# A change to a kernel

A Trainium2 kernel in Tile for eight cores. Each change is traced through the code before it is run; then its result is given, and at the end why.

## The inputs

From the reference program:

~~~python
kernel_name = 'mk_adj_ffn_d2_adj_r2_4f2064'
~~~

The reference program's inputs, by name, type and shape, before any split over the cores:

~~~text
x: bfloat16 [2048, 512]
adj: bfloat16 [2048, 2048]
L0_gnn_W_seq: bfloat16 [512, 512]
L0_gnn_a1: bfloat16 [32]
L0_gnn_a2: bfloat16 [32]
L0_gnn_W_out: bfloat16 [512, 512]
L0_gnn_b_out: bfloat16 [512]
L0_ffn_gate_w: bfloat16 [512, 8]
L0_ffn_w_gate: bfloat16 [8, 512, 384]
L0_ffn_w_up: bfloat16 [8, 512, 384]
L0_ffn_w_down: bfloat16 [8, 384, 512]
L1_ffn_Wr: bfloat16 [512, 8]
L1_ffn_br: bfloat16 [8]
L1_ffn_W1: bfloat16 [8, 512, 2048]
L1_ffn_b1: bfloat16 [8, 2048]
L1_ffn_W2: bfloat16 [8, 2048, 512]
L1_ffn_b2: bfloat16 [8, 512]
~~~

## The kernel

This version passes the check below. Parts that the changes do not touch are left out, as marked.

~~~python
from contextlib import ExitStack
import numpy as np
import ml_dtypes
import concourse.bass as bass
import concourse.tile as tile
from concourse import mybir
from concourse.kernels.custom_comms.mesh import (
    tile_mesh_allgather_device,
    tile_mesh_alltoall_device,
)
F32 = mybir.dt.float32
BF16 = mybir.dt.bfloat16
FP16 = mybir.dt.float16
I32 = mybir.dt.int32
U32 = mybir.dt.uint32
AF = mybir.ActivationFunctionType
OP = mybir.AluOpType
AX = mybir.AxisListType
PSUM = bass.MemoryType.PSUM
DRAM = bass.MemoryType.DRAM
GROUPS = [list(range(8))]
N, D, H, DH = 2048, 512, 16, 32
E, I0, HID, CAP = 8, 384, 2048, 512
EPS = 1e-5
VW = 528
NACT = 12
ALL = ("core_a", "core_b", "hbm")
def input_shard_spec():
    return {
        "x": (ALL, None),
        "L1_ffn_W1": (ALL, None, None),
        "L1_ffn_b1": (ALL, None),
        "L1_ffn_W2": (ALL, None, None),
        "L1_ffn_b2": (ALL, None),
    }
def _consts():
    p = np.arange(128)
    cols = {}
    cols["ident"] = np.eye(128)
    cols["two"] = 2 * np.eye(128)
    cols["tri"] = (p[:, None] < p[None, :]).astype(np.float32)
    rep = np.zeros((128, 128))
    rep[:32] = (p[None, :] % 32 == np.arange(32)[:, None])
    cols["rep"] = rep
    m = np.zeros((128, 4, 128))
    for cb in range(4):
        for c in range(128):
# ... lines 48 to 50 left out
    md = np.zeros((128, 4))
    for g in range(4):
        for s in range(4):
            h = 2 * (g + 4 * (s // 2)) + s % 2
            md[32 * g + h, s] = 1
            md[32 * g + 16, s] = -1 if h < NACT else 0
    cols["mD"] = md
    ix = np.zeros((128, 16, 3))
    for b in range(16):
        ix[:, b, 0] = 2 * p + b % 2
        ix[:, b, 1] = b // 2
        ix[:, b, 2] = 1
    cols["ix"] = ix.reshape(128, 48)
    cols["ones"] = np.ones((128, 128))
    off, arrs, at = {}, [], 0
    for k, v in cols.items():
# ... lines 67 to 69 left out
    return np.concatenate(arrs, axis=1).astype(ml_dtypes.bfloat16), off
def kernel(tc, ins, outs, dbg=None):
    nc = tc.nc
    out = outs[0]
    pid = nc.partition_id()
# ... lines 75 to 77 left out
    def dump(name, ap, shape=None):
        if dbg is not None:
            shp = [int(s) for s in ap.shape]
            t = nc.dram_tensor("dbg_" + name, shp, ap.dtype)
            nc.sync.dma_start(out=t[:], in_=ap)
            dbg.append("dbg_" + name)
    with (
        tc.sbuf_pool(name="cst", bufs=1) as cst,
        tc.sbuf_pool(name="res", bufs=1) as res,
        tc.sbuf_pool(name="sm", bufs=2) as sm,
        tc.sbuf_pool(name="w0", bufs=1) as w0,
        ExitStack() as late,
        ExitStack() as moe_w,
        tc.tile_pool(name="dr", bufs=1, space=DRAM) as dr,
    ):
        x0 = res.tile([128, 2, D], BF16, name="x0")
        nc.sync.dma_start(out=x0[:], in_=ins["x"][:, :].rearrange("(a p) f -> p a f", p=128))
        a12 = cst.tile([32, 2], BF16, name="a12")
        nc.scalar.dma_start(out=a12[:, 0:1], in_=ins["L0_gnn_a1"][:].rearrange("(d o) -> d o", o=1))
        nc.scalar.dma_start(out=a12[:, 1:2], in_=ins["L0_gnn_a2"][:].rearrange("(d o) -> d o", o=1))
        cp = cst.tile([128, carr.shape[1]], BF16, name="cp")
        nc.scalar.dma_start(out=cp[:], in_=cdram[:, :])
        def C(k):
            o, n = coff[k]
            return cp[:, o : o + n]
        ident = C("ident")
        wseq = w0.tile([128, 4, D], BF16, name="wseq")
        nc.sync.dma_start(out=wseq[:], in_=ins["L0_gnn_W_seq"][:, :].rearrange("(k p) n -> p k n", p=128))
        adjR = w0.tile([128, 2, N], BF16, name="adjR")
        nc.sync.dma_start(out=adjR[:], in_=ins["adj"][bass.ds(pid * 256, 256), :].rearrange("(a p) n -> p a n", p=128))
        wout = w0.tile([128, 4, D], BF16, name="wout")
        bout = cst.tile([1, D], BF16, name="bout")
        adjC = w0.tile([128, 16, 256], BF16, name="adjC")
        gw = cst.tile([128, 4, E], BF16, name="gw")
        wr = cst.tile([128, 4, E], BF16, name="wr")
        br = cst.tile([128, E], BF16, name="br")
        wg, wu, wd = [], [], []
        wm = moe_w.enter_context(tc.sbuf_pool(name="wm", bufs=1, side="right"))
        for e in range(E):
            wg.append(wm.tile([128, 4, I0], BF16, name=f"wg{e}"))
            wu.append(wm.tile([128, 4, I0], BF16, name=f"wu{e}"))
            wd.append(wm.tile([128, 3, D], BF16, name=f"wd{e}"))
        b1r = cst.tile([16, 128], BF16, name="b1r")
        b2b = cst.tile([128, D], BF16, name="b2b")
        ohe = cst.tile([128, E], F32, name="ohe")
        zero = cst.tile([128, 1024], BF16, name="zero")
        part = [dr.tile([N, 256], BF16, name=f"part{hf}") for hf in range(2)]
        gate_ = cst.tile([1, 2], BF16, name="gate_")
        def late_loads(after):
            with tc.manual_schedule(engines={mybir.EngineType.SP}):
                nc.sync.dma_start(out=gate_[:], in_=after)
# ... lines 129 to 146 left out
        mhalf = cst.tile([128, 2], F32, name="mhalf")
        nc.gpsimd.memset(mhalf[:], -0.5)
        nc.vector.memset(zero[:, 0:512], 0.0)
        iota8 = cst.tile([128, 8], F32, name="iota8")
        iotaS = cst.tile([128, 128], FP16, name="iotaS")
        def late_consts():
            nc.gpsimd.memset(zero[:, 512:1024], 0.0)
            nc.gpsimd.iota(iota8[:], pattern=[[1, 8]], base=0, channel_multiplier=0, allow_small_or_imprecise_dtypes=True)
            nc.gpsimd.iota(iotaS[:], pattern=[[1, 128]], base=1, channel_multiplier=0, allow_small_or_imprecise_dtypes=True)
            nc.gpsimd.tensor_scalar(out=xm1[:], in0=x0[:], scalar1=-1.0, scalar2=None, op0=OP.add)
        def send(cc, i, dst, src, **pattern):
            inc = cc.remote_dma_broadcast_einops(dst, src, remote_sem=cc.sems[i], **pattern)
            cc.wait_inc(cc.sems[i], inc, acquire=[dst])
        AG = "R p f -> S p R f"
        class Norm:
            def __init__(self, chunks):
                self.chunks = chunks
                self.st = sm.tile([128, 2, chunks, 6], F32, name=f"ln_st{chunks}")
                self.mv = sm.tile([128, 2, 2], F32, name="ln_mv")
                self.rs = sm.tile([128, 2], F32, name="ln_rs")
            def stats(self, a, c, src):
                nc.vector.bn_stats(out=self.st[:, a, c, :], in_=src)
            def finish(self, a, post=None):
                nc.vector.bn_aggr(out=self.mv[:, a, :], in_=self.st[:, a, :, :].rearrange("p c s -> p (c s)"))
                ve = sm.tile([128, 1], F32, name="ln_ve", bufs=4)
                nc.vector.tensor_scalar(out=ve[:], in0=self.mv[:, a, 1:2], scalar1=EPS, scalar2=None, op0=OP.add)
                nc.gpsimd.tensor_tensor(out=self.rs[:, a : a + 1], in0=ve[:], in1=mhalf[:, 0:1], op=OP.pow)
                if post is not None:
                    nc.gpsimd.tensor_tensor(out=self.rs[:, a : a + 1], in0=self.rs[:, a : a + 1], in1=post, op=OP.mult)
            def apply(self, a, src, dst):
                nc.vector.tensor_scalar(
                    out=dst, in0=src, scalar1=self.mv[:, a, 0:1], scalar2=self.rs[:, a : a + 1], op0=OP.subtract, op1=OP.mult,
                )
        def transpose_rows(src, dst, a, psp, on_act):
            pt = psp.tile([128, 4, 128], BF16, name="tp", bufs=2)
            for k in range(4):
                nc.tensor.transpose(out=pt[:, k, :], in_=src[:, k * 128 : (k + 1) * 128], identity=ident)
            if on_act:
                nc.scalar.copy(out=dst[:, :, a * 128 : (a + 1) * 128], in_=pt[:])
            else:
                nc.vector.tensor_copy(out=dst[:, :, a * 128 : (a + 1) * 128], in_=pt[:])
        def top2(lg, sel, wt):
            v8 = sm.tile([128, 2, 8], F32, name="t2_v")
            ix = sm.tile([128, 2, 8], U32, name="t2_i")
            ixf = sm.tile([128, 2, 2], F32, name="t2_f")
            d = sm.tile([128, 2, 1], F32, name="t2_d")
            g = sm.tile([128, 2, 2], F32, name="t2_g")
            oh = sm.tile([128, 2, 2, 8], F32, name="t2_o")
# ... lines 195 to 207 left out
            if sel is not None:
                nc.vector.tensor_tensor(out=sel, in0=oh[:, :, 0, :], in1=oh[:, :, 1, :], op=OP.add)
            nc.vector.reciprocal(out=g[:, :, 0:1], in_=g[:, :, 0:1])
            nc.vector.tensor_tensor(out=oh[:, :, 1, :], in0=oh[:, :, 1, :], in1=g[:, :, 1:2].to_broadcast([128, 2, 8]), op=OP.mult)
            nc.vector.tensor_tensor(out=oh[:, :, 1, :], in0=oh[:, :, 1, :], in1=oh[:, :, 0, :], op=OP.add)
            nc.vector.tensor_tensor(out=wt, in0=oh[:, :, 1, :], in1=g[:, :, 0:1].to_broadcast([128, 2, 8]), op=OP.mult)
        def warm(psp, n, tag="warm", bufs=1):
            w = psp.tile([128, 512], F32, name=tag, bufs=bufs)
            for _ in range(n):
                nc.tensor.matmul(w[:], lhsT=zero[:, 0:128], rhs=zero[:, 0:512], start=True, stop=True)
        x1 = res.tile([128, 2, D], F32, name="x1")
        x2 = res.tile([128, 2, D], F32, name="x2")
        x3 = res.tile([128, 2, D], F32, name="x3")
        adjT = res.tile([128, 16, 256], BF16, name="adjT")
        dinv = res.tile([128, 2], F32, name="dinv")
        xm1 = x2
        moT = late.enter_context(tc.sbuf_pool(name="moT", bufs=1))
        sym = moT.tile([128, 16, 256], BF16, name="sym")
        late.enter_context(tc.manual_schedule(engines={mybir.EngineType.PE, mybir.EngineType.DVE, mybir.EngineType.Activation, mybir.EngineType.Pool}))
        with tc.sbuf_pool(name="ga", bufs=1) as ga, tc.sbuf_pool(name="gq", bufs=2) as gq:
            Vall = ga.tile([128, 8, 2 * VW], BF16, name="Vall")
            FT = ga.tile([128, 8, 256], BF16, name="FT")
            R = ga.tile([128, 4, 256], BF16, name="R")
            with (
                tc.psum_pool(name="p0", bufs=1) as p0,
                tc.collective(replica_groups=GROUPS, shared_outs=[FT[:], Vall[:]], sems=2) as cc,
            ):
                xn = ga.tile([128, 2, D], BF16, name="xn")
                xnT = ga.tile([128, 4, 256], BF16, name="xnT")
                ln = Norm(1)
                for a in range(2):
                    ln.stats(a, 0, x0[:, a, :])
                    ln.finish(a)
                warm(p0, 12, "sq", 2)
                A1 = ga.tile([128, 4, 128], BF16, name="A1")
                A2 = ga.tile([128, 4, 128], BF16, name="A2")
                mA = C("mA").rearrange("p (k c) -> p k c", k=4)
                mDf = ga.tile([128, 4], F32, name="mDf")
                for a in range(2):
                    ln.apply(a, x0[:, a, :], xn[:, a, :])
                for a in range(2):
                    transpose_rows(xn[:, a, :], xnT, a, p0, a == 1)
                ac = p0.tile([128, 16], F32, name="small", bufs=1)
                nc.tensor.matmul(ac[:, 0:2], lhsT=C("rep")[0:32, :], rhs=a12[:], start=True, stop=True)
                acs = ga.tile([128, 2], F32, name="acs")
                nc.vector.tensor_copy(out=acs[:], in_=ac[:, 0:2])
                nc.vector.tensor_scalar(out=A2[:], in0=mA, scalar1=acs[:, 1:2], scalar2=None, op0=OP.mult)
                nc.vector.tensor_scalar(out=A1[:], in0=mA, scalar1=acs[:, 0:1], scalar2=None, op0=OP.mult)
                nc.vector.tensor_copy(out=mDf[:], in_=C("mD"))
                seqT = ga.tile([128, 4, 256], BF16, name="seqT")
                for cb in range(4):
                    ps = p0.tile([128, 256], F32, name="sT", bufs=2)
# ... lines 260 to 265 left out
                pay = ga.tile([128, 2, VW], BF16, name="pay")
                es = ga.tile([128, 2, H], F32, name="es")
                s2T = p0.tile([128, 256], F32, name="sT", bufs=2)
                for cb in range(4):
                    nc.tensor.matmul(s2T[:], lhsT=A2[:, cb, :], rhs=seqT[:, cb, :], start=(cb == 0), stop=(cb == 3))
                FTo = ga.tile([128, 256], BF16, name="FTo")
                nc.scalar.activation(out=FTo[:], in_=s2T[:], func=AF.Exp, scale=0.8)
                sqs = []
                sq = p0.tile([128, D], F32, name="sq", bufs=2)
# ... lines 275 to 278 left out
                for a in range(2):
                    sl = slice(a * 128, (a + 1) * 128)
                    s2 = p0.tile([128, 16], F32, name="small", bufs=1)
# ... lines 282 to 284 left out
                    if a == 1:
                        sq = p0.tile([128, D], F32, name="sq", bufs=2)
# ... lines 287 to 294 left out
                    nc.vector.tensor_copy(out=v[:, :, 32:33], in_=es[:, a, :].rearrange("p (h o) -> p h o", o=1))
                send(cc, 1, Vall[:], pay[:].rearrange("p a c -> p (a c)"), repeat=AG)
                late_consts()
                late_loads(Vall[0:1, 0, 0:2])
                s1 = p0.tile([128, 256], F32, name="sT", bufs=2)
                for cb in range(4):
                    nc.tensor.matmul(s1[:], lhsT=A1[:, cb, :], rhs=seqT[:, cb, :], start=(cb == 0), stop=(cb == 3))
                EE = ga.tile([128, 256], BF16, name="EE")
                nc.scalar.activation(out=EE[:], in_=s1[:], func=AF.Exp, scale=0.8)
                for q in range(4):
                    nc.vector.tensor_scalar(out=R[:, q, :], in0=EE[:], scalar1=mDf[:, q : q + 1], scalar2=None, op0=OP.mult)
                for q in range(8):
                    pt = p0.tile([128, 4, 128], BF16, name="tp", bufs=2)
                    for bb in range(2):
                        b = q * 2 + bb
                        for a in range(2):
                            nc.tensor.transpose(out=pt[:, 2 * bb + a, :], in_=adjR[:, a, b * 128 : (b + 1) * 128], identity=ident)
                    dst = adjT[:, 2 * q : 2 * q + 2, :].rearrange("p b i -> p (b i)")
                    src = pt[:].rearrange("p k i -> p (k i)")
                    if q % 2:
                        nc.scalar.copy(out=dst, in_=src)
                    else:
                        nc.vector.tensor_copy(out=dst, in_=src)
            Vb = Vall[:].rearrange("p r (a c) -> p (r a) c", a=2)
            FTb = FT[:].rearrange("p r (a c) -> p (r a) c", a=2)
            hid = ga.tile([128, 2, D], BF16, name="hid")
            with (
                tc.psum_pool(name="pa", bufs=1) as pa, tc.psum_pool(name="pz", bufs=2) as pz,
            ):
                accM = [pa.tile([128, 15 * 33], F32, name=f"accM{ib}") for ib in range(2)]
                accC = pa.tile([128, 512], F32, name="accC")
                def acc(ib, h):
                    return accC[:, ib * 33 : ib * 33 + 33] if h == 15 else accM[ib][:, h * 33 : h * 33 + 33]
                def zmm(dst, m, b):
                    g, sl = m % 4, 2 * (m // 4)
                    nc.tensor.matmul(
                        dst, lhsT=FTb[32 * g : 32 * g + 32, b, :],
                        rhs=R[32 * g : 32 * g + 32, sl : sl + 2, :].rearrange("p h i -> p (h i)"), start=True, stop=True,
                    )
                def attn(Q, b, heads):
                    for ib in range(2):
                        for h in heads:
                            nc.tensor.matmul(
                                acc(ib, h), lhsT=Q[:, h, ib * 128 : (ib + 1) * 128], rhs=Vb[:, b, h * 33 : h * 33 + 33],
                                start=False, stop=(b == 15), skip_group_check=True,
                            )
                def plain(b):
                    for ib in range(2):
                        nc.tensor.matmul(
                            accM[ib][:, 0 : NACT * 33], lhsT=adjT[:, b, ib * 128 : (ib + 1) * 128], rhs=Vb[:, b, 0 : NACT * 33],
                            start=False, stop=False, skip_group_check=True,
                        )
                def mul(eng, Q, T, b, t):
                    eng.tensor_tensor(
                        out=Q[:, 4 * t : 4 * t + 4, :], in0=T[:, 4 * t : 4 * t + 4, :],
                        in1=adjT[:, b : b + 1, :].to_broadcast([128, 4, 256]), op=OP.mult,
                    )
# ... lines 352 to 355 left out
                for b in range(17):
                    if b < 16:
                        T = gq.tile([128, NACT, 256], BF16, name="T")
                        Q = gq.tile([128, H, 256], BF16, name="Q")
                    for t in range(3):
                        if b < 16:
                            z = pz.tile([128, 4, 256], F32, name="z")
# ... lines 363 to 365 left out
                            if t != 1:
                                c = t // 2
                                zc = pz.tile([128, 2, 256], F32, name="zc", bufs=1)
                                zmm(zc[:].rearrange("p h i -> p (h i)"), 6 + c, b)
                            nc.scalar.activation(out=T[:, 4 * t : 4 * t + 4, :], in_=z[:], func=AF.Relu)
                            if t == 0:
                                mul(nc.gpsimd, Q, T, b, 0)
                            if t != 1:
                                nc.vector.scalar_tensor_tensor(
                                    out=Q[:, 12 + 2 * c : 14 + 2 * c, :], in0=zc[:], scalar=1.0,
                                    in1=adjT[:, b : b + 1, :].to_broadcast([128, 2, 256]), op0=OP.max, op1=OP.mult,
                                )
                        if t == 0 and prev is not None:
                            mul(nc.vector, prev[0], prev[1], b - 1, 2)
                        if t == 1 and b >= 4:
                            for q in ((b - 4,) if b < 14 else (2 * b - 18, 2 * b - 17)):
                                nc.vector.tensor_tensor(out=sym[:, q, :], in0=adjC[:, q, :], in1=adjT[:, q, :], op=OP.add)
                        if t == 2 and b < 16:
                            mul(nc.vector, Q, T, b, 1)
                        if t == 2 and b in (1, 2):
                            for _ in range(5):
                                nc.tensor.matmul(accC[:, 66:512], lhsT=zero[:, 0:128], rhs=zero[:, 0:446], start=False, stop=False, skip_group_check=True)
                        if prev is not None:
                            if t == 0:
                                plain(b - 1)
                            elif t == 1:
                                attn(prev[0], b - 1, (12, 13, 14, 15, 4, 5, 6, 7))
                            else:
                                attn(prev[0], b - 1, (0, 1, 2, 3, 8, 9, 10, 11))
                    prev = (Q, T) if b < 16 else None
                for ib in range(2):
                    rc = sm.tile([128, 16], F32, name="rc")
                    v = accM[ib][:].rearrange("p (h c) -> p h c", h=15)
                    nc.vector.reciprocal(out=rc[:, 0:15], in_=v[:, :, 32])
                    nc.vector.reciprocal(out=rc[:, 15:16], in_=accC[:, ib * 33 + 32 : ib * 33 + 33])
                    nc.vector.tensor_tensor(
                        out=hid[:, ib, 0:480].rearrange("p (h c) -> p h c", h=15), in0=v[:, :, 0:32],
                        in1=rc[:, 0:15].rearrange("p (h o) -> p h o", o=1).to_broadcast([128, 15, 32]), op=OP.mult,
                    )
                    nc.vector.tensor_scalar(out=hid[:, ib, 480:512], in0=accC[:, ib * 33 : ib * 33 + 32], scalar1=rc[:, 15:16], scalar2=None, op0=OP.mult)
            dump("hid", hid[:])
            with tc.psum_pool(name="p1", bufs=1) as p1:
                hT = ga.tile([128, 4, 256], BF16, name="hT")
                xn2 = ga.tile([128, 2, D], BF16, name="xn2")
                xT = moT.tile([128, 4, 256], BF16, name="xT")
                ln = Norm(1)
                os_ = [p1.tile([128, D], F32, name="o", bufs=2) for _ in range(2)]
                warm(p1, 6)
                for a in range(2):
                    nc.tensor.matmul(os_[a][:], lhsT=C("ones")[0:1, :], rhs=bout[:], start=True, stop=False)
                for a in range(2):
                    transpose_rows(hid[:, a, :], hT, a, p1, True)
                for a in range(2):
                    o = os_[a]
                    for k in range(4):
                        nc.tensor.matmul(o[:], lhsT=hT[:, k, a * 128 : (a + 1) * 128], rhs=wout[:, k, :], start=False, stop=(k == 3))
                    ex = x3[:, a, :]
                    nc.scalar.activation(out=ex, in_=o[:], func=AF.Exp)
                    nc.vector.scalar_tensor_tensor(out=ex, in0=ex, scalar=1.0, in1=xm1[:, a, :], op0=OP.min, op1=OP.add)
                    nc.vector.scalar_tensor_tensor(out=x1[:, a, :], in0=o[:], scalar=0.0, in1=ex, op0=OP.max, op1=OP.add)
                    ln.stats(a, 0, x1[:, a, :])
                    ln.finish(a)
                warm(p1, 16)
                for a in range(2):
                    ln.apply(a, x1[:, a, :], xn2[:, a, :])
                    transpose_rows(xn2[:, a, :], xT, a, p1, True)
        dump("x1", x1[:])
        w1 = late.enter_context(tc.sbuf_pool(name="w1", bufs=1))
        W1 = w1.tile([128, 4, HID], BF16, name="W1")
        nc.sync.dma_start(out=W1[:], in_=ins["L1_ffn_W1"][0].rearrange("(k p) n -> p k n", p=128))
        W2 = w1.tile([128, 16, D], BF16, name="W2")
        nc.sync.dma_start(out=W2[:], in_=ins["L1_ffn_W2"][0].rearrange("(k p) n -> p k n", p=128))
        U = [w1.tile([128, 8, D], BF16, name=f"U{hf}") for hf in range(2)]
        u = [w1.tile([128, 2, 256], BF16, name=f"u{hf}") for hf in range(2)]
        hd = w1.tile([128, 2], F32, name="hd")
        with tc.sbuf_pool(name="mq", bufs=3) as mq:
            cw = mq.tile([128, 2, E], F32, name="cw", bufs=1)
            with tc.psum_pool(name="p3", bufs=4) as p3, tc.psum_pool(name="p4", bufs=2) as p4:
                with tc.psum_pool(name="p2", bufs=1) as p2:
                    pl = p2.tile([128, 2, E], F32, name="pl", bufs=1)
# ... lines 446 to 448 left out
                    lg = sm.tile([128, 2, E], F32, name="lg")
# ... lines 450 to 452 left out
                    def down(e, aT):
                        for a in range(2):
                            y = p4.tile([128, D], F32, name="y")
                            for ic in range(3):
                                nc.tensor.matmul(y[:], lhsT=aT[:, ic, a * 128 : (a + 1) * 128], rhs=wd[e][:, ic, :], start=(ic == 0), stop=(ic == 2))
                            src = x1 if e == 0 else x2
                            nc.vector.scalar_tensor_tensor(out=x2[:, a, :], in0=y[:], scalar=cw[:, a, e : e + 1], in1=src[:, a, :], op0=OP.mult, op1=OP.add)
                    for e in range(E):
                        aT = mq.tile([128, 3, 256], BF16, name="aT")
                        for ic in range(3):
                            gu = p3.tile([128, 2, 256], F32, name="gu")
# ... lines 464 to 468 left out
                            sg = mq.tile([128, 256], BF16, name="sg")
                            nc.scalar.activation(out=sg[:], in_=gu[:, 0, :], func=AF.Silu)
                            nc.vector.tensor_tensor(out=aT[:, ic, :], in0=gu[:, 1, :], in1=sg[:], op=OP.mult)
                        if e == 4:
                            dg = p2.tile([128, 2], F32, name="dg")
                            for a in range(2):
                                for b in range(16):
                                    nc.tensor.matmul(dg[:, a : a + 1], lhsT=sym[:, b, a * 128 : (a + 1) * 128], rhs=C("ones")[:, 0:1], start=(b == 0), stop=(b == 15))
                            dgs = sm.tile([128, 2], F32, name="dgs")
# ... lines 478 to 487 left out
        Zg = [fe.tile([128, 8, D], BF16, name=f"Zg{hf}") for hf in range(2)]
        zt = [fe.tile([128, 2, 256], BF16, name=f"zt{hf}") for hf in range(2)]
        table = dr.tile([8 * 128, 2 * D], BF16, name="table")
        selA = fe.tile([16, 8, 256], BF16, name="selA")
# ... lines 492 to 495 left out
        ln = Norm(1)
# ... lines 497 to 504 left out
        with tc.psum_pool(name="p6", bufs=1) as p6:
            zps = [p6.tile([128, 512], F32, name=f"zp{i}") for i in range(4)]
            yps = [p6.tile([128, 512], F32, name=f"yp{i}") for i in range(4)]
# ... lines 508 to 513 left out
                    nc.tensor.matmul(zp, lhsT=C("two"), rhs=u[hf][:, a, :], start=True, stop=False)
# ... lines 515 to 533 left out
        if True:
            row = fe.tile([128, 2, D], BF16, name="row")
# ... lines 536 to 538 left out
            selT = fe.tile([16, 256], BF16, name="selT")
            ohb = fe.tile([16, 2], BF16, name="ohb")
            with tc.psum_pool(name="p7", bufs=1) as p7:
                ohbb = sm.tile([1, 24], BF16, name="ohbb")
                nc.vector.memset(ohbb[:], 0.0)
                nc.vector.tensor_copy(out=ohbb[:, 8:16], in_=ohe[0:1, :])
                ohp = p7.tile([16, 2], F32, name="ohp")
                nc.tensor.matmul(ohp[:, 0:1], lhsT=ohbb[:, 8:24], rhs=C("ones")[0:1, 0:1], start=True, stop=True)
                nc.tensor.matmul(ohp[:, 1:2], lhsT=ohbb[:, 0:16], rhs=C("ones")[0:1, 0:1], start=True, stop=True)
                nc.vector.tensor_copy(out=ohb[:], in_=ohp[:])
                xT4 = fe.tile([128, 4, 256], BF16, name="xT4")
                for a in range(2):
                    transpose_rows(row[:, a, :], xT4, a, p7, a == 1)
                st_ = p7.tile([16, 256], F32, name="st_")
                swb = fe.tile([128, 2, 16], BF16, name="swb")
                pl = p7.tile([128, 2, E], F32, name="pl7", bufs=1)
# ... lines 555 to 557 left out
                lg = sm.tile([128, 2, E], F32, name="lg")
# ... lines 559 to 566 left out
            ixg = fe.tile([128, 16, 4], F32, name="ixg")
            nc.vector.tensor_copy(out=ixg[:, :, 0:3], in_=C("ix").rearrange("p (b c) -> p b c", c=3))
            csx = fe.tile([128, 17], F32, name="csx")
            nc.vector.memset(csx[:, 0:1], 0.0)
            ge = fe.tile([128, 16, 5], F32, name="ge")
            nc.vector.memset(ge[:, :, 0:1], 1.0)
            xg = fe.tile([128, 4, D], BF16, name="xg")
            gate = fe.tile([128, 4], F32, name="gate")
            idg = fe.tile([128, 4], I32, name="idg")
            ids = fe.tile([128, 4], I32, name="ids")
            with tc.psum_pool(name="p8", bufs=1) as p8:
                se = p8.tile([128, 16, 2], F32, name="se")
# ... lines 579 to 581 left out
                ses = fe.tile([128, 16], F32, name="ses")
                seb = fe.tile([128, 16], BF16, name="seb")
                csb = fe.tile([128, 16], BF16, name="csb")
# ... lines 585 to 588 left out
                rk = p8.tile([128, 16], F32, name="rk")
                nc.tensor.matmul(rk[:], lhsT=C("ones"), rhs=csb[:], start=True, stop=False)
                nc.tensor.matmul(rk[:], lhsT=C("tri"), rhs=seb[:], start=False, stop=True)
                slot = fe.tile([128, 16], F32, name="slot")
# ... lines 593 to 595 left out
                sb_ = fe.tile([128, 16], F32, name="sb_")
                nc.vector.tensor_reduce(out=sb_[:], in_=ge[:, :, 1:4], axis=AX.X, op=OP.add)
                qq = fe.tile([128, 16], F32, name="qq")
                nc.vector.scalar_tensor_tensor(out=qq[:], in0=sb_[:], scalar=-128.0, in1=slot[:], op0=OP.mult, op1=OP.add)
                oh4 = fe.tile([128, 16, 4], F32, name="oh4")
                nc.vector.tensor_tensor(out=oh4[:], in0=ge[:, :, 0:4], in1=ge[:, :, 1:5], op=OP.subtract)
                vals = fe.tile([128, 16, 4, 4], BF16, name="vals")
# ... lines 603 to 608 left out
                S = fe.tile([128, 16, 128], BF16, name="S")
                pi = p8.tile([128, 16], F32, name="pi")
# ... lines 611 to 614 left out
                pis = fe.tile([128, 4, 4], F32, name="pis")
                nc.vector.tensor_copy(out=pis[:].rearrange("p s c -> p (s c)"), in_=pi[:])
                fi = fe.tile([128, 4], F32, name="fi")
# ... lines 618 to 625 left out
                em = fe.tile([128, 4], F32, name="em")
# ... lines 627 to 630 left out
            xgT = [fe.tile([128, 4, 256], BF16, name=f"xgT{h}") for h in range(2)]
            hTt = [fe.tile([128, 16, 256], BF16, name=f"hTt{h}") for h in range(2)]
            yo = fe.tile([128, 2, 4, 256], BF16, name="yo")
            fin = [fe.tile([128, 2, 256], BF16, name=f"fin{hf}") for hf in range(2)]
            back, finA = U, Zg
            fv = [fe.tile([128, 8, 256], BF16, name=f"finB{a}") for a in range(2)]
# ... lines 637 to 640 left out
            with tc.psum_pool(name="p9", bufs=1) as p9:
                b1T = p9.tile([128, 16], BF16, name="b1T")
                nc.tensor.transpose(out=b1T[:], in_=b1r[:], identity=ident[0:16, 0:16])
                b1s = fe.tile([128, 16], F32, name="b1s")
                nc.vector.tensor_copy(out=b1s[:], in_=b1T[:])
                bg = fe.tile([128, 4, D], F32, name="bg")
                warm(p9, 14, "ph", 3)
                for h in range(2):
                    for s in range(2):
                        transpose_rows(xg[:, 2 * h + s, :], xgT[h], s, p9, s == 1)
                    for hb in range(16):
                        ph = p9.tile([128, 512], F32, name="ph", bufs=3)
# ... lines 653 to 658 left out
                def w2(hf, s):
                    cs = slice(hf * 256, (hf + 1) * 256)
                    py = p9.tile([128, 512], F32, name="ph", bufs=3)[:, 0:256]
# ... lines 662 to 670 left out
                    last.setdefault(hf, []).append(i)
                def exchange(hf):
                    send(cc, hf, back[hf][:], part[hf][:].rearrange("(q a) f -> q (a f)", a=2), rearrange="R (S p) f -> S p R f")
                def total(hf, a):
                    pf_ = p9.tile([128, 512], F32, name="pf_", bufs=2)[:, 0:256]
                    for r in range(8):
                        nc.tensor.matmul(pf_, lhsT=ident, rhs=back[hf][:, r, a * 256 : (a + 1) * 256], start=(r == 0), stop=(r == 7))
                    nc.vector.tensor_tensor(out=fin[hf][:, a, :], in0=pf_, in1=x3[:, a, hf * 256 : (hf + 1) * 256], op=OP.add)
# ... lines 679 to 699 left out
~~~

## The check

Each version is built for the chip and then run in the instruction-level simulator with its race detector on. The run must end, and the outputs must be finite and agree with the reference within bounds. A version can fail by a data race, a semaphore race, a deadlock, NaN or inf, wrong values, a read of memory that it has not written, or a refusal by the build. The simulator fills memory that was never written with NaN and refuses most reads of bytes that still belong to an earlier tile. Tile gives a tile its slot at its first write; tiles of one tag take their slots in the order in which the code first writes them, while other ready work may be reordered; a deadlock over slots is found when the kernel is built.

## Change 1, to the kernel above

~~~diff
--- before.py
+++ after.py
@@ -27,7 +27,6 @@
 ALL = ("core_a", "core_b", "hbm")
 def input_shard_spec():
     return {
-        "x": (ALL, None),
         "L1_ffn_W1": (ALL, None, None),
         "L1_ffn_b1": (ALL, None),
         "L1_ffn_W2": (ALL, None, None),
@@ -91,7 +90,7 @@
         tc.tile_pool(name="dr", bufs=1, space=DRAM) as dr,
     ):
         x0 = res.tile([128, 2, D], BF16, name="x0")
-        nc.sync.dma_start(out=x0[:], in_=ins["x"][:, :].rearrange("(a p) f -> p a f", p=128))
+        nc.sync.dma_start(out=x0[:], in_=ins["x"][bass.ds(pid * 256, 256), :].rearrange("(a p) f -> p a f", p=128))
         a12 = cst.tile([32, 2], BF16, name="a12")
         nc.scalar.dma_start(out=a12[:, 0:1], in_=ins["L0_gnn_a1"][:].rearrange("(d o) -> d o", o=1))
         nc.scalar.dma_start(out=a12[:, 1:2], in_=ins["L0_gnn_a2"][:].rearrange("(d o) -> d o", o=1))
@@ -215,6 +214,88 @@
             w = psp.tile([128, 512], F32, name=tag, bufs=bufs)
             for _ in range(n):
                 nc.tensor.matmul(w[:], lhsT=zero[:, 0:128], rhs=zero[:, 0:512], start=True, stop=True)
+        def exact_attention(accM, accC, Vall):
+            with tc.sbuf_pool(name="fb", bufs=1) as fb, tc.psum_pool(name="pf", bufs=1) as pf:
+                av = fb.tile([128, 2, 32], BF16, name="av")
+                for i, k in enumerate(("L0_gnn_a1", "L0_gnn_a2")):
+                    nc.scalar.dma_start(out=av[:, i, :], in_=ins[k][:].rearrange("(o d) -> o d", o=1).to_broadcast([128, 32]))
+                seqb = Vall[:].rearrange("p r c -> p (r c)")
+                s1 = fb.tile([128, 2, H], F32, name="s1")
+                s2 = fb.tile([128, H], F32, name="s2")
+                s2T = fb.tile([48, N], BF16, name="s2T")
+                S = fb.tile([128, N], F32, name="S")
+                tmp = fb.tile([128, 512], F32, name="tmp")
+                PT = fb.tile([128, 16, 128], BF16, name="PT")
+                hi = fb.tile([128, 2, D], BF16, name="hi")
+                hiT = fb.tile([128, 8, 128], BF16, name="hiT")
+                s3 = fb.tile([128, 48], BF16, name="s3")
+                def project(src):
+                    ln = Norm(1)
+                    ln.stats(0, 0, src)
+                    ln.finish(0)
+                    ln.apply(0, src, tmp[:])
+                    nc.vector.tensor_copy(out=hi[:, 0, :], in_=tmp[:])
+                    nc.vector.tensor_tensor(out=hi[:, 1, :], in0=tmp[:], in1=hi[:, 0, :], op=OP.subtract)
+                    pt = pf.tile([128, 8, 128], BF16, name="pt")
+                    for k in range(8):
+                        nc.tensor.transpose(out=pt[:, k, :], in_=hi[:, k // 4, k % 4 * 128 : k % 4 * 128 + 128], identity=ident)
+                    nc.scalar.copy(out=hiT[:], in_=pt[:])
+                    sq = pf.tile([128, D], F32, name="sq")
+                    for k in range(8):
+                        nc.tensor.matmul(sq[:], lhsT=hiT[:, k, :], rhs=wseq[:, k % 4, :], start=(k == 0), stop=(k == 7))
+                    return sq
+                def score(sq, i, dst):
+                    nc.vector.tensor_tensor(
+                        out=tmp[:].rearrange("p (h c) -> p h c", h=H), in0=sq[:].rearrange("p (h c) -> p h c", h=H),
+                        in1=av[:, i : i + 1, :].to_broadcast([128, H, DH]), op=OP.mult,
+                    )
+                    nc.vector.tensor_reduce(out=dst, in_=tmp[:].rearrange("p (h c) -> p h c", h=H), axis=AX.X, op=OP.add)
+                for a in range(2):
+                    score(project(x0[:, a, :]), 0, s1[:, a, :])
+                for b in range(16):
+                    xb = fb.tile([128, D], BF16, name="xb")
+                    nc.scalar.dma_start(out=xb[:], in_=ins["x"][b * 128 : (b + 1) * 128, :])
+                    sq = project(xb[:])
+                    nc.scalar.copy(out=seqb[:, b * D : (b + 1) * D], in_=sq[:])
+                    score(sq, 1, s2[:])
+                    for i in range(3):
+                        nc.vector.tensor_copy(out=s3[:, 16 * i : 16 * i + 16], in_=s2[:])
+                        if i < 2:
+                            nc.vector.tensor_tensor(out=s2[:], in0=s2[:], in1=s3[:, 16 * i : 16 * i + 16], op=OP.subtract)
+                    pt = pf.tile([128, 8, 128], BF16, name="pt")
+                    nc.tensor.transpose(out=pt[0:48, 0, :], in_=s3[:], identity=ident)
+                    nc.scalar.copy(out=s2T[:, b * 128 : (b + 1) * 128], in_=pt[0:48, 0, :])
+                mh = fb.tile([48, 16], F32, name="mh")
+                nc.vector.tensor_tensor(out=mh[:], in0=ident[0:48, 0:16], in1=ident[0:48, 16:32], op=OP.add)
+                nc.vector.tensor_tensor(out=mh[:], in0=mh[:], in1=ident[0:48, 32:48], op=OP.add)
+                P = hi[:].rearrange("p a f -> p (a f)")
+                for h in range(H):
+                    one = fb.tile([48, 128], BF16, name="one")
+                    nc.vector.tensor_scalar(out=one[:], in0=C("ones")[0:48, :], scalar1=mh[:, h : h + 1], scalar2=None, op0=OP.mult)
+                    for ib in range(2):
+                        for c in range(4):
+                            cs = slice(c * 512, (c + 1) * 512)
+                            ps = pf.tile([128, 512], F32, name="ps")
+                            nc.tensor.matmul(ps[:], lhsT=one[:], rhs=s2T[:, cs], start=True, stop=True)
+                            nc.vector.tensor_scalar(out=S[:, cs], in0=ps[:], scalar1=s1[:, ib, h : h + 1], scalar2=None, op0=OP.add)
+                            nc.vector.scalar_tensor_tensor(out=S[:, cs], in0=S[:, cs], scalar=0.2, in1=S[:, cs], op0=OP.mult, op1=OP.max)
+                            nc.vector.tensor_scalar(out=tmp[:], in0=adjR[:, ib, cs], scalar1=65500.0, scalar2=-65500.0, op0=OP.mult, op1=OP.add)
+                            nc.vector.tensor_tensor(out=S[:, cs], in0=S[:, cs], in1=tmp[:], op=OP.add)
+                        m = fb.tile([128, 4], F32, name="m")
+                        nc.vector.tensor_reduce(out=m[:, 0:1], in_=S[:], axis=AX.X, op=OP.max)
+                        nc.vector.tensor_scalar(out=m[:, 1:2], in0=m[:, 0:1], scalar1=-1.0, scalar2=None, op0=OP.mult)
+                        for c in range(2):
+                            nc.scalar.activation(out=P, in_=S[:, c * 1024 : (c + 1) * 1024], func=AF.Exp, bias=m[:, 1:2], accum_out=m[:, 2 + c : 3 + c])
+                            pt = pf.tile([128, 8, 128], BF16, name="pt")
+                            for q in range(8):
+                                nc.tensor.transpose(out=pt[:, q, :], in_=P[:, q * 128 : (q + 1) * 128], identity=ident)
+                            nc.vector.tensor_copy(out=PT[:, 8 * c : 8 * c + 8, :], in_=pt[:])
+                        po = pf.tile([128, DH], F32, name="po")
+                        for b in range(16):
+                            nc.tensor.matmul(po[:], lhsT=PT[:, b, :], rhs=seqb[:, b * D + h * DH : b * D + h * DH + DH], start=(b == 0), stop=(b == 15))
+                        dst = accC[:, ib * 33 : ib * 33 + 33] if h == 15 else accM[ib][:, h * 33 : h * 33 + 33]
+                        nc.vector.tensor_copy(out=dst[:, 0:32], in_=po[:])
+                        nc.vector.tensor_tensor(out=dst[:, 32:33], in0=m[:, 2:3], in1=m[:, 3:4], op=OP.add)
         x1 = res.tile([128, 2, D], F32, name="x1")
         x2 = res.tile([128, 2, D], F32, name="x2")
         x3 = res.tile([128, 2, D], F32, name="x3")
@@ -223,8 +304,9 @@
         xm1 = x2
         moT = late.enter_context(tc.sbuf_pool(name="moT", bufs=1))
         sym = moT.tile([128, 16, 256], BF16, name="sym")
+        xT = moT.tile([128, 4, 256], BF16, name="xT")
         late.enter_context(tc.manual_schedule(engines={mybir.EngineType.PE, mybir.EngineType.DVE, mybir.EngineType.Activation, mybir.EngineType.Pool}))
-        with tc.sbuf_pool(name="ga", bufs=1) as ga, tc.sbuf_pool(name="gq", bufs=2) as gq:
+        with tc.sbuf_pool(name="ga", bufs=1) as ga, ExitStack() as gat:
             Vall = ga.tile([128, 8, 2 * VW], BF16, name="Vall")
             FT = ga.tile([128, 8, 256], BF16, name="FT")
             R = ga.tile([128, 4, 256], BF16, name="R")
@@ -318,9 +400,13 @@
             Vb = Vall[:].rearrange("p r (a c) -> p (r a) c", a=2)
             FTb = FT[:].rearrange("p r (a c) -> p (r a) c", a=2)
             hid = ga.tile([128, 2, D], BF16, name="hid")
-            with (
-                tc.psum_pool(name="pa", bufs=1) as pa, tc.psum_pool(name="pz", bufs=2) as pz,
-            ):
+            bad = ga.tile([128, 6], BF16, name="bad")
+            ext = ga.tile([128, 4], F32, name="ext")
+            for i, op in enumerate((OP.max, OP.min)):
+                nc.vector.tensor_reduce(out=ext[:, i : i + 1], in_=EE[:], axis=AX.X, op=op)
+            with tc.psum_pool(name="pa", bufs=1) as pa:
+                gq = gat.enter_context(tc.sbuf_pool(name="gq", bufs=2))
+                pz = gat.enter_context(tc.psum_pool(name="pz", bufs=2))
                 accM = [pa.tile([128, 15 * 33], F32, name=f"accM{ib}") for ib in range(2)]
                 accC = pa.tile([128, 512], F32, name="accC")
                 def acc(ib, h):
@@ -367,6 +453,11 @@
                                 c = t // 2
                                 zc = pz.tile([128, 2, 256], F32, name="zc", bufs=1)
                                 zmm(zc[:].rearrange("p h i -> p (h i)"), 6 + c, b)
+                            g = (3, 0, 2)[t]
+                            nc.tensor.matmul(
+                                accC[:, 70:512], lhsT=zero[32 * g : 32 * g + 32, 0:128], rhs=zero[32 * g : 32 * g + 32, 0:442],
+                                start=False, stop=False, skip_group_check=True,
+                            )
                             nc.scalar.activation(out=T[:, 4 * t : 4 * t + 4, :], in_=z[:], func=AF.Relu)
                             if t == 0:
                                 mul(nc.gpsimd, Q, T, b, 0)
@@ -382,9 +473,37 @@
                                 nc.vector.tensor_tensor(out=sym[:, q, :], in0=adjC[:, q, :], in1=adjT[:, q, :], op=OP.add)
                         if t == 2 and b < 16:
                             mul(nc.vector, Q, T, b, 1)
+                        if t == 1 and 1 <= b <= 8:
+                            for q in (2 * b - 2, 2 * b - 1):
+                                for ib in range(2):
+                                    nc.tensor.matmul(
+                                        accC[:, 66 + ib : 67 + ib], lhsT=adjT[:, q, ib * 128 : (ib + 1) * 128], rhs=C("ones")[:, 0:1],
+                                        start=False, stop=False, skip_group_check=True,
+                                    )
+                        if t == 1 and b in (1, 2):
+                            nc.vector.tensor_reduce(
+                                out=ext[:, b + 1 : b + 2], in_=Vall[:].rearrange("p r (a h c) -> p r a h c", a=2, c=33)[:, :, :, :, 32],
+                                axis=AX.XYZ, op=(OP.max, OP.min)[b - 1],
+                            )
+                        if t == 1 and b == 3:
+                            for i, (bound, op) in enumerate(((32.0, OP.is_gt), (-32.0, OP.is_lt), (8.0, OP.is_gt), (-8.0, OP.is_lt))):
+                                nc.gpsimd.tensor_scalar(out=bad[:, i : i + 1], in0=ext[:, i : i + 1], scalar1=float(np.exp(bound)), scalar2=None, op0=op)
+                        if t == 1 and b == 9:
+                            nc.vector.tensor_scalar(out=bad[:, 4:6], in0=accC[:, 66:68], scalar1=0.5, scalar2=None, op0=OP.is_lt)
+                            flag = ga.tile([128, 1], I32, name="flag")
+                        if t == 1 and b == 10:
+                            for i in range(6):
+                                nc.tensor.matmul(accC[:, 68:69], lhsT=C("ones"), rhs=bad[:, i : i + 1], start=False, stop=False, skip_group_check=True)
+                        if t == 1 and b == 11:
+                            nc.vector.tensor_copy(out=flag[:], in_=accC[:, 68:69])
+                        if t == 1 and b == 13:
+                            unsafe = nc.values_load(
+                                flag[0:1, 0:1], engines=[mybir.EngineType.PE, mybir.EngineType.DVE, mybir.EngineType.Activation, mybir.EngineType.Pool, mybir.EngineType.SP],
+                                min_val=0, max_val=768, skip_runtime_bounds_check_because="it is only compared with zero",
+                            )
                         if t == 2 and b in (1, 2):
                             for _ in range(5):
-                                nc.tensor.matmul(accC[:, 66:512], lhsT=zero[:, 0:128], rhs=zero[:, 0:446], start=False, stop=False, skip_group_check=True)
+                                nc.tensor.matmul(accC[:, 70:512], lhsT=zero[:, 0:128], rhs=zero[:, 0:442], start=False, stop=False, skip_group_check=True)
                         if prev is not None:
                             if t == 0:
                                 plain(b - 1)
@@ -393,42 +512,43 @@
                             else:
                                 attn(prev[0], b - 1, (0, 1, 2, 3, 8, 9, 10, 11))
                     prev = (Q, T) if b < 16 else None
-                for ib in range(2):
-                    rc = sm.tile([128, 16], F32, name="rc")
-                    v = accM[ib][:].rearrange("p (h c) -> p h c", h=15)
-                    nc.vector.reciprocal(out=rc[:, 0:15], in_=v[:, :, 32])
-                    nc.vector.reciprocal(out=rc[:, 15:16], in_=accC[:, ib * 33 + 32 : ib * 33 + 33])
-                    nc.vector.tensor_tensor(
-                        out=hid[:, ib, 0:480].rearrange("p (h c) -> p h c", h=15), in0=v[:, :, 0:32],
-                        in1=rc[:, 0:15].rearrange("p (h o) -> p h o", o=1).to_broadcast([128, 15, 32]), op=OP.mult,
-                    )
-                    nc.vector.tensor_scalar(out=hid[:, ib, 480:512], in0=accC[:, ib * 33 : ib * 33 + 32], scalar1=rc[:, 15:16], scalar2=None, op0=OP.mult)
-            dump("hid", hid[:])
-            with tc.psum_pool(name="p1", bufs=1) as p1:
-                hT = ga.tile([128, 4, 256], BF16, name="hT")
-                xn2 = ga.tile([128, 2, D], BF16, name="xn2")
-                xT = moT.tile([128, 4, 256], BF16, name="xT")
-                ln = Norm(1)
-                os_ = [p1.tile([128, D], F32, name="o", bufs=2) for _ in range(2)]
-                warm(p1, 6)
-                for a in range(2):
-                    nc.tensor.matmul(os_[a][:], lhsT=C("ones")[0:1, :], rhs=bout[:], start=True, stop=False)
-                for a in range(2):
-                    transpose_rows(hid[:, a, :], hT, a, p1, True)
-                for a in range(2):
-                    o = os_[a]
-                    for k in range(4):
-                        nc.tensor.matmul(o[:], lhsT=hT[:, k, a * 128 : (a + 1) * 128], rhs=wout[:, k, :], start=False, stop=(k == 3))
-                    ex = x3[:, a, :]
-                    nc.scalar.activation(out=ex, in_=o[:], func=AF.Exp)
-                    nc.vector.scalar_tensor_tensor(out=ex, in0=ex, scalar=1.0, in1=xm1[:, a, :], op0=OP.min, op1=OP.add)
-                    nc.vector.scalar_tensor_tensor(out=x1[:, a, :], in0=o[:], scalar=0.0, in1=ex, op0=OP.max, op1=OP.add)
-                    ln.stats(a, 0, x1[:, a, :])
-                    ln.finish(a)
-                warm(p1, 16)
-                for a in range(2):
-                    ln.apply(a, x1[:, a, :], xn2[:, a, :])
-                    transpose_rows(xn2[:, a, :], xT, a, p1, True)
+                gat.close()
+                with tc.If(unsafe != 0, preferred_fallthrough_block=False):
+                    exact_attention(accM, accC, Vall)
+                with tc.psum_pool(name="p1", bufs=1) as p1:
+                    hT = ga.tile([128, 4, 256], BF16, name="hT")
+                    xn2 = ga.tile([128, 2, D], BF16, name="xn2")
+                    ln = Norm(1)
+                    os_ = [p1.tile([128, D], F32, name="o", bufs=2) for _ in range(2)]
+                    warm(p1, 10)
+                    for a in range(2):
+                        nc.tensor.matmul(os_[a][:], lhsT=C("ones")[0:1, :], rhs=bout[:], start=True, stop=False)
+                    for ib in range(2):
+                        rc = sm.tile([128, 16], F32, name="rc")
+                        v = accM[ib][:].rearrange("p (h c) -> p h c", h=15)
+                        nc.vector.reciprocal(out=rc[:, 0:15], in_=v[:, :, 32])
+                        nc.vector.reciprocal(out=rc[:, 15:16], in_=accC[:, ib * 33 + 32 : ib * 33 + 33])
+                        nc.vector.tensor_tensor(
+                            out=hid[:, ib, 0:480].rearrange("p (h c) -> p h c", h=15), in0=v[:, :, 0:32],
+                            in1=rc[:, 0:15].rearrange("p (h o) -> p h o", o=1).to_broadcast([128, 15, 32]), op=OP.mult,
+                        )
+                        nc.vector.tensor_scalar(out=hid[:, ib, 480:512], in0=accC[:, ib * 33 : ib * 33 + 32], scalar1=rc[:, 15:16], scalar2=None, op0=OP.mult)
+                        transpose_rows(hid[:, ib, :], hT, ib, p1, True)
+                    for a in range(2):
+                        o = os_[a]
+                        for k in range(4):
+                            nc.tensor.matmul(o[:], lhsT=hT[:, k, a * 128 : (a + 1) * 128], rhs=wout[:, k, :], start=False, stop=(k == 3))
+                        ex = x3[:, a, :]
+                        nc.scalar.activation(out=ex, in_=o[:], func=AF.Exp)
+                        nc.vector.scalar_tensor_tensor(out=ex, in0=ex, scalar=1.0, in1=xm1[:, a, :], op0=OP.min, op1=OP.add)
+                        nc.vector.scalar_tensor_tensor(out=x1[:, a, :], in0=o[:], scalar=0.0, in1=ex, op0=OP.max, op1=OP.add)
+                        ln.stats(a, 0, x1[:, a, :])
+                        ln.finish(a)
+                    warm(p1, 16)
+                    for a in range(2):
+                        ln.apply(a, x1[:, a, :], xn2[:, a, :])
+                        transpose_rows(xn2[:, a, :], xT, a, p1, True)
+                dump("hid", hid[:])
         dump("x1", x1[:])
         w1 = late.enter_context(tc.sbuf_pool(name="w1", bufs=1))
         W1 = w1.tile([128, 4, HID], BF16, name="W1")
~~~

### Trace

1. The hunks in order.
 - `input_shard_spec` loses `"x"`; `x0` is loaded at `bass.ds(pid * 256, 256)`.
 - `exact_attention` is added, with pools `fb` (SBUF) and `pf` (PSUM).
 - `xT` moves up in `moT`; `gq` and `pz` now hang on an ExitStack `gat`.
 - `bad`, `ext` and two reduces of `EE` are added.
 - Each `t` with `b < 16` gets a K=32 filler matmul into `accC[:, 70:512]`.
 - `accC` columns 66 to 68 now carry degrees and a count; `flag` is loaded into registers.
 - The older filler shrinks to 70:512.
 - `gat.close()`, a `tc.If`, then `p1` opened inside `pa`, with `hid` finished beside the transposes.

2. Input x. Without a shard entry `x` should be whole on each core, as `adj` is: it has no entry and is read by `bass.ds(pid * 256, 256)`. Rows are pid*256 to pid*256+255; at pid 7 the last is 2047. The rearrange gives [128, 2, 512], the shape of `x0`. The branch reads `ins["x"][b * 128 : (b + 1) * 128, :]`, and b=15 ends at row 2048. Both stay in bounds.

3. PSUM space. In the loop: `accM0` and `accM1` hold 495 fp32 each, one bank each; `accC` one; `z` is 4 KiB, two banks times two buffers, four; `zc` one. The sum is 8. In the branch, with `pz` closed: 3 plus `pt`, `sq`, `ps`, `po`, 7. In `p1`: 3 plus `o` twice, `warm`, `tp` twice, exactly 8. Each phase fits. Closing order is `pz`, `gq`, then later `p1`, `pa`, `ga`, which is nested.

4. SBUF in the branch. `fb` holds 4096 (`s2T`) + 8192 (`S`) + 2048 (`tmp`) + 4096 (`PT`) + 2048 (`hi`) + 2048 (`hiT`) + 1024 (`xb`) and under 1 KiB of small tiles, about 24 KiB. `gq`, closed before, held 2 × (6144 + 8192) = 28672 bytes. New `ga` tiles are a few bytes each. Space is not exceeded.

5. Does the filler in `accC` harm the attention sums in columns 0 to 65, or the new columns? It uses `start=False`, so by the Trainium skill's page on PSUM it clears no bits; it adds or writes zeros in 70 to 511. Degrees use 66 and 67, the count 68. No column overlaps.

6. What do 66 to 68 start from? The initialising lines (352 to 355) are left out. The printed old filler already wrote 66:512 with `start=False` and zero data, but nobody read it, so it proves little. If `accC` was opened by a start matmul, a column is either zero with its bit set or has its bit clear, and the first `start=False` write overwrites it. Both give the right sum. The unseen lines have to open the bank anyway, since `attn` also accumulates there with `start=False`.

7. Degrees by hand. At b=1, q is 0 and 1; at b=4, 6 and 7; at b=8, 14 and 15. Sixteen blocks are added for each `ib`, each contracting 128 rows of `adjT`, written whole in the `p0` section. The read is at b=9, t=1, after all. The PE writes `accC` and DVE reads it: Tile's bank-level tracking orders them, and the code order is the same on both engines, so no cycle arises.

8. Row tiles. The filler has K=32 at partition 32g with g = (3, 0, 2). The PSUM page warns that two TensorE writes from different row tiles into one bank × quadrant collide. Which pairs can overlap? For b ≥ 1 `plain` or `attn` stands between fillers with K=128, using every row group. At b=0 there is no `prev`. The z matmuls lie on left-out lines; `zmm` takes g = m % 4, and `6 + c` for `zc` leaves m = 2t and 2t+1 for `z`. Then t=0 uses groups 0, 1, 2 and filler 3; t=1 uses 2, 3 and filler 0; t=2 uses 0, 1, 3 and filler 2.

9. Between the g=3 filler and the g=0 filler lies m=3, on row group 3, in another bank. It needs the same rows, so it follows the g=3 filler, and the g=0 filler starts after it by the in-order start the tensor page states. Likewise m=4 (group 0) separates fillers 0 and 2, and at b=1 m=6 (group 2) separates fillers 2 and 3. The filler always takes a row group the z and zc matmuls of that `t` leave free, in another bank. The last drain cycles of the earlier filler are not settled by these lines, so a small risk stays.

10. The guard's values. `ext` 0 and 1 are the max and min of `EE`; 2 and 3 come at b=1 and b=2 from `Vall`, where 2 × 16 × 33 = 1056 = 2·VW, so the view splits exactly and index 32 is the column that `es` was copied into. The comparisons at b=3 on GpSimd touch only SBUF. `bad[:, 4:6]` is written at b=9, and all six columns are read at b=10. Every byte has a writer before its reader.

11. The count: six matmuls with `ones` leave at most 6 × 128 = 768 in column 68, equal to `max_val=768`. DVE copies it to `flag` as I32 at b=11; the engines load it at b=13. A PSUM read by DVE into SBUF is legal. `flag` is allocated at b=9, before its first write.

12. Is the branch entered? Thresholds are exp(±32) on the 0.8-scaled exponentials and exp(±8) on `es`; entry needs huge scores or a row with no neighbour. The generator is not printed, but even when entered the branch must be sound.

13. Branch operands. `transpose` out is bf16 from bf16; `s3` [128, 48] goes to `pt[0:48]`; `one` [48, 128] meets `s2T` [48, 512]. `score` has one PSUM input. `po` goes PSUM to PSUM with one PSUM input, in fp32. `seqb` needs 8192 of 8448 columns. `wseq`, `adjR` and `x0` are still allocated. With one-buffer tags `pt` and `sq`, every reader of a tile precedes the next write in code order. No collective is inside, so cores may diverge.

14. How Tile carries dependencies over the `If` that may not be taken: the block is scheduled as one unit, so `accM` and the `sm` slots of `Norm` are ordered around it. `values_load` covers all five engines.

15. After the `If`: PE does 10 warm matmuls, opens `os_` with `bout`, then transposes `hid` per `ib`; DVE produces `hid[:, ib]` before each. `tp` has two slots, freed by ScalarE copies. Two `o` banks with `start=True` each are separate. `xT` has the same pool and name, now bound earlier and written only in `p1`. No wait points backwards.

16. Weighing: the riskiest new access is the K=32 filler into the shared `accC` bank, answered by the row-group choice `g = (3, 0, 2)[t]` and the same-group matmul between fillers. Second is the `If` inside manual scheduling. No fault is met, so the forecast is that the version passes.

Verdict before the run: it passes the check (chance of passing: 80 in 100).

### Result

The version failed with a data race.

~~~text
concourse.bass_interp.WorkerRaceCondition: Worker process crashed during simulation: 1 (exit code 1), 2 (exit code 1), 3 (exit code 1), 4 (exit code 1), 5 (exit code 1), 6 (exit code 1), 7 (exit code 1), 8 (exit code 1)
Worker 1 raised bass_rust.PsumBankConflict: PSUM bank conflict (core 0): PE WRITE(accC_430) and the earlier PE WRITE(accC_430) both use PSUM bank 2, partitions 0-31, and nothing orders them: the earlier instruction is PE instruction #200 and engine PE is only synchronized with PE instructions through #186. PSUM collision: two Tensor Engine matmuls from different row tiles (stationary operands at SBUF partitions 96 and 0, tiling mode 32x128) write the same PSUM bank quadrant (partitions 0-127 and 0-127) without ordering. The PE array runs different row tiles of one tiling mode concurrently; on  [cut]
Prior Instruction I-441 :  PE Matmult out=[dt.float32@accC_430_set+70:[[512, 128], [1, 442]]] in=[dt.bfloat16@zero_162_set+98304:[[1024, 32], [1, 442]], dt.bfloat16@zero_162_set+98304:[[1024, 32], [1, 128]]] start_tensor_calc=False stop_tensor_calc=False tile_size=(32, 128) tile_position=(96, 0) ldweights=False  layer=timed_kernel
Current Instruction I-448 :  PE Matmult out=[dt.float32@accC_430_set+70:[[512, 128], [1, 442]]] in=[dt.bfloat16@zero_162_set:[[1024, 32], [1, 442]], dt.bfloat16@zero_162_set:[[1024, 32], [1, 128]]] start_tensor_calc=False stop_tensor_calc=False tile_size=(32, 128) tile_position=(0, 0) ldweights=False  layer=timed_kernel
Prior Instruction Traceback:
File "kernel.py", line 457, in kernel
nc.tensor.matmul(
Current Instruction Traceback:
File "kernel.py", line 457, in kernel
~~~

## Trying a fix

The message names two PE writes to accC[:, 70:512] in PSUM bank 2: prior I-441 (PE instruction #200) from tile position (96, 0), current I-448 from (0, 0), both tile_size (32, 128). PE is synchronized only through #186. Some text is cut. The new line g = (3, 0, 2)[t] gives group 3 at t=0 and group 0 at t=1. Step 9 takes in-order start for completion: a matmul between them in another bank orders no write. t=1 to t=2 moves from group 0 to 2, the same slip. All fillers must leave distinct row tiles, or a real wait must separate them. K=128, as the older filler, plain and attn use for accC, removes partial row tiles from the bank; fixing one g would still mix tile sizes there.

~~~diff
--- before.py
+++ after.py
@@ -454,7 +454,6 @@
                                 zc = pz.tile([128, 2, 256], F32, name="zc", bufs=1)
                                 zmm(zc[:].rearrange("p h i -> p (h i)"), 6 + c, b)
-                            g = (3, 0, 2)[t]
                             nc.tensor.matmul(
-                                accC[:, 70:512], lhsT=zero[32 * g : 32 * g + 32, 0:128], rhs=zero[32 * g : 32 * g + 32, 0:442],
+                                accC[:, 70:512], lhsT=zero[:, 0:128], rhs=zero[:, 0:442],
                                 start=False, stop=False, skip_group_check=True,
                             )
~~~

Every printed write to accC in the loop then has K=128, so no two of them come from different row tiles. The filler still adds zeros to columns 70 to 511, and no space, slot or count changes. zero[:, 0:512] is written on all 128 partitions. The z and zc matmuls stay in their own banks. What remains is a fault the first one hid, most likely around values_load, the tc.If or the pool closings under manual scheduling. Chance of passing: 80 in 100.

The patched version passed the check.

The run confirms that full-height fillers remove the reported conflict and that no second fault shows in this check; the patched version was not run on a chip. The patch cures the fault and keeps the filler at every `t`, but gives up its place on a row group of its own. Mixed tile sizes in the bank are not the reported fault: the message speaks of different row tiles of one tiling mode. By that wording one fixed row group for all fillers, set at the line of `g`, should also serve. In the loop `plain` writes `accM`, not `accC`; `attn` and the older filler are the writers of `accC` that had K=128 before the change. That `prev` is None at `b=0` is likely, resting on a left-out line.

## Why change 1 failed

The deciding rule is in the message and in the Trainium skill's page on PSUM: different row tiles of one tiling mode must not write the same PSUM bank and quadrant at the same time, and software must order them. Tile's queue order is not enough across row tiles. Before the change the printed writes to `accC` in the loop, `attn` and the older filler, had K=128 and so used no two row tiles.

On a chip the PSUM page measured error 1004 for overlapping row tiles at 4 or more columns. Whether this pair overlaps, with a z matmul probably on row group 3 between them, is not run, so harm is unclear.

The trace in hindsight. Step 8 asked the right question and cited the right hazard. Step 9 closed it with "the g=0 filler starts after it by the in-order start", which is true of starts but is no wait.

The tensor page gives ordered starts and ends, yet it also has matmuls on different row groups start about 4 ns apart and run concurrently. Order is therefore not exclusion. Step 9 even left the drain unsettled, then step 16 counted it as answered.

The printed code showed enough to distrust it: `g` changes with `t`, and the filler's bank is always `accC`. The z matmuls, whose row groups step 8 could only infer from `zmm` because their calls are left out, were given the weight of a wait. The patched version needs no such argument, since its fillers span all row groups.

The counts in steps 3, 4, 11 and 13 hold on recount.

To carry over. When matmuls on part of the rows (K=32 here) are added and several of them, in one tiling mode, write one PSUM bank in the same quadrant, check that all use one row tile, or that a wait or an explicit drain separates different row tiles; queue order, or a 32-row matmul into another bank between them, does not count as either.
